# A change to a kernel

A Trainium2 kernel in raw Bass. Each change is traced through the code before it is run; then its result is given, and at the end why.

## The inputs

From the reference program:

~~~python
kernel_name = 'mk_cond_resid_d4_seqx_r4_8ca259'
~~~

The reference program's inputs, by name, type and shape:

~~~text
x: float32 [64, 64, 512]
itok_B_0_3: int32 [64]
itok_B_0_6: int32 [64]
itok_B_0_7: int32 [64]
itok_B_1_198: int32 [64]
L0_cond_W_base: float32 [512, 512]
L0_cond_Wt: float32 [512, 512]
L0_cond_A: float32 [4, 16, 512]
L0_cond_B_w: float32 [4, 512, 16]
L0_cond_Wp: float32 [512, 512]
L0_cond_scaling: float32 [4]
L1_cond_W: float32 [512, 512]
L1_cond_A: float32 [8, 16, 512]
L1_cond_Bm: float32 [8, 512, 16]
L1_cond_scalings: float32 [8]
L2_cond_weights: float32 [8, 64, 64]
L3_cond_weights: float32 [200, 64, 64]
~~~

## The kernel

This version passes the check below. Parts that the changes do not touch are left out, as marked.

~~~python
from contextlib import ExitStack
import concourse.bass as bass
from concourse import mybir
ALU = mybir.AluOpType
ACT = mybir.ActivationFunctionType
F32 = mybir.dt.float32
F32R = mybir.dt.float32r
I32 = mybir.dt.int32
PART = 128
BATCH = 64
SEQ = 64
D = 512
RANK = 16
E0 = 4
E1 = 8
E2 = 8
E3 = 200
KC = D // PART
PAIRS = BATCH * SEQ // PART
QUAD = 4
QUADS = PAIRS // QUAD
EARLY_W3 = 25
# ... lines 23 to 25 left out
ZR = 4 * RANK
def p_slot(i):
    return QUAD * (i & 1)
def wait(eng, sem, value):
    if not isinstance(value, int) or value > 0:
        eng.wait_ge(sem, value)
def build(nc, x, e0_ids, e1_ids, e2_ids, e3_ids, w_base, w_t, a0, b0, w_p, s0, w1, a1, b1, s1, w2, w3, out):
    ctx = ExitStack()
    with ctx:
        def sb(name, shape, dt=F32, of=ctx):
            return of.enter_context(nc.sbuf_tensor(name, shape, dt))
        def sem(name):
            return ctx.enter_context(nc.semaphore(name))
        v_table = nc.dram_tensor("v_table", [T0_ROWS + R1, 2 * D], F32, kind="Internal").ap()
        ident = sb("ident", [PART, PART])
        ident2 = sb("ident2", [PART, SEQ])
# ... lines 42 to 48 left out
        w3_rows = sb("w3_rows", [PART, PAIRS], I32)
        first = ExitStack()
        w1_sb = sb("w1_sb", [PART, KC, D], of=first)
        wp_sb = sb("wp_sb", [PART, KC, D], of=first)
        first.close()
        g01 = sb("g01", [PART, 2, KC, D], F32R)
        second = ExitStack()
        wb_sb = sb("wb_sb", [PART, KC, D], of=second)
        wt_sb = sb("wt_sb", [PART, KC, D], of=second)
        second.close()
        xh = [sb(f"xh{n}", [PART, D], F32R) for n in range(2)]
        xl = [sb(f"xl{n}", [PART, D], F32R) for n in range(2)]
        y_rest = [sb(f"y_rest{n}", [PART, D]) for n in range(2)]
        u_sel = [sb(f"u_sel{n}", [PART, KC, 2, ZR], F32R) for n in range(2)]
        third = ExitStack()
        wpT = sb("wpT", [PART, 2, KC, D], F32R, of=third)
        third.close()
        t0_parts = sb("t0_parts", [PART, E1 // 2, 2, D], F32R, of=third)
        third.close()
        o_sb = sb("o_sb", [PART, QUAD, D])
        yy = [sb(f"yy{n}", [PART, KC, 2, PART], F32R) for n in range(2)]
# ... lines 70 to 94 left out
        u_tab = sb("u_tab", [PART, 2, KC, E0 + E1, RANK], F32R)
        w2T = sb("w2T", [PART, E2, SEQ])
        w3_all = sb("w3_all", [PART, PAIRS, SEQ])
        p_mix = sb("p_mix", [PART, 2 * QUAD, 2, PART], F32R)
        w2_diag = [sb(f"w2_diag{u}", [PART, PART]) for u in range(QUAD)]
        x_raw = sb("x_raw", [PART, QUAD, D])
        z = [sb(f"z{n}", [PART, PART], F32R) for n in range(2)]
        z_part = sb("z_part", [PART, 2, PART])
        v_sel = [sb(f"v_sel{u}", [PART, 2, D], F32R) for u in range(QUAD)]
        y_ps = [ctx.enter_context(nc.psum_tensor(f"y_ps{n}", [PART, 2 * D], F32)) for n in range(2)]
        o_ps = [ctx.enter_context(nc.psum_tensor(f"o_ps{n}", [PART, D], F32)) for n in range(2)]
        z_ps = ctx.enter_context(nc.psum_tensor("z_ps", [PART, D], F32))
        p_ps = ctx.enter_context(nc.psum_tensor("p_ps", [PART, D], F32))
        bank = [y_ps[0][:, 0:D], y_ps[0][:, D:], y_ps[1][:, 0:D], y_ps[1][:, D:],
                o_ps[0][:, :], o_ps[1][:, :], z_ps[:, :], p_ps[:, :]]
        ones_set = sem("ones_set")
        ident_set = sem("ident_set")
        ident2_set = sem("ident2_set")
        zero_set = sem("zero_set")
        ids_in, e3_in = sem("ids_in"), sem("e3_in")
        a1_in, w1_in, wb_in = sem("a1_in"), sem("w1_in"), sem("wb_in")
# ... lines 116 to 122 left out
        setup_ps = sem("setup_ps")
        setup_act = sem("setup_act")
        setup_dve = sem("setup_dve")
        table_out = sem("table_out")
        iota_set, code_step, code_set, rows_set = sem("iota_set"), sem("code_step"), sem("code_set"), sem("rows_set")
        w2_placed = sem("w2_placed")
        p_done, ph_set, pl_set = sem("p_done"), sem("ph_set"), sem("pl_set")
        x_in = [sem(f"x_in{h}") for h in range(2)]
        xh_set, xl_set = sem("xh_set"), sem("xl_set")
        y_done, yh_set, yl_set = sem("y_done"), sem("yh_set"), sem("yl_set")
        rest_set = sem("rest_set")
        z_rest, z_rest2 = sem("z_rest"), sem("z_rest2")
        u_placed = sem("u_placed")
        z_done, zh_set, zl_set = sem("z_done"), sem("zh_set"), sem("zl_set")
        v_in = [sem(f"v_in{u}") for u in range(QUAD)]
        v_twice = sem("v_twice")
# ... lines 139 to 143 left out
        ORDER = {"wpT_0": 0, "wpT_1": 1, "wpT_2": 2, "wpT_3": 3, "v0": 4, "a1T": 1, "g1_0": 5, "v0T": 2,
# ... lines 145 to 147 left out
        ACT_STEPS = ["wpT_0", "b0_high", "wpT_1", "wpT_2", "wpT_3", "v0", "a1T", "g1_0", "v0T", "g1_1",
# ... lines 149 to 151 left out
        DVE_STEPS = ["wpT_0", "wpT_1", "wpT_2", "wpT_3", "b0_low", "a1T", "v0T", "g1_0", "g1_1",
# ... lines 153 to 155 left out
        ACT_DONE = {name: n + 1 for n, name in enumerate(ACT_STEPS)}
        DVE_DONE = {name: n + 1 for n, name in enumerate(DVE_STEPS)}
        place = {name: n for n, name in enumerate(ORDER)}
        def bank_of(name):
            return bank[ORDER[name]]
        block = ctx.enter_context(nc.Block())
        @block.sync
        def _(sp):
# ... lines 164 to 172 left out
            sp.dma_start(a1_sb[:, :], a1.rearrange("f r d -> (f r) d")).then_inc(a1_in, 16)
            sp.dma_start(wb_sb[:, :, :], w_base.rearrange("(c p) d -> p c d", p=PART)).then_inc(wb_in, 16)
            sp.dma_start(b1_sb[:, :, :, :], b1.rearrange("e (p s) r -> p e s r", s=KC)).then_inc(b1_in, 16)
            sp.dma_start(s1_sb[:, :], s1.partition_broadcast(PART)).then_inc(b1_in, 16)
            sp.dma_start(a0_sb[:, :], a0.rearrange("e r d -> (e r) d")).then_inc(a0_in, 16)
            sp.dma_start(w2_sb[:, :, :], w2.rearrange("(n g) c d -> (g c) n d", g=2)).then_inc(w2_in, 16)
            sp.dma_start(wt_sb[:, :, :], w_t.rearrange("(c p) d -> p c d", p=PART)).then_inc(wt_in, 16)
            def load(i, h):
                wait(sp, xl_set, QUAD * (i - 1) + 2 * h + 2)
                sp.dma_start(x_raw[:, 2 * h:2 * h + 2, :],
                             x_rows[:, bass.ds(QUAD * i + 2 * h, 2), :]).then_inc(x_in[h], 16)
            def store_last(u):
                sp.wait_ge(o_set, QUAD * (QUADS - 1) + u + 1)
                sp.dma_start(out_rows[:, PAIRS - QUAD + u, :], o_sb[:, u, :]).then_inc(o_out[u // 2], 16)
            def store(i, h):
                sp.wait_ge(o_set, QUAD * i + 2 * h + 2)
                sp.dma_start(out_rows[:, bass.ds(QUAD * i + 2 * h, 2), :],
                             o_sb[:, 2 * h:2 * h + 2, :]).then_inc(o_out[h], 16)
            for h in range(2):
                load(0, h)
            def fetch_v(i, u):
                wait(sp, o_done, QUAD * (i - 1) + u + 1)
                code = sp.value_load(ef_code[0:1, bass.ds(QUAD * i + u, 1)], min_val=0, max_val=(E0 * E1) ** 2 - 1)
                for b in range(2):
                    ef = (code >> (5 * b)) & (E0 * E1 - 1)
                    f = (code >> (5 * b + 2)) & (E1 - 1)
                    for part, row in ((0, ef * RANK), (1, f * RANK + T0_ROWS)):
                        to = 32 * b + 16 * part
                        sp.dma_start(v_sel[u][to:to + RANK, :, :].rearrange("p h d -> p (h d)").bitcast(F32),
                                     v_table[bass.ds(row, RANK), :]).then_inc(v_in[u], 16)
            sp.wait_ge(setup_dve, DVE_DONE["v1_low"])
            sp.dma_start(v_table[T0_ROWS:, :],
# ... lines 205 to 207 left out
                sp.dma_start(v_table[PART * n:PART * n + PART, :],
                             t0_parts[:, n, :, :].rearrange("p h d -> p (h d)").bitcast(F32)).then_inc(table_out, 16)
            sp.wait_ge(table_out, 16 * (1 + E1 // 2))
            sp.wait_ge(zero_set, 7 + QUAD)
            sp.wait_ge(code_set, 1)
            for u in range(QUAD):
                fetch_v(0, u)
            def turn(i):
                for h in range(2):
                    load(i + 1, h)
                    store(i, h)
                    for u in range(2 * h, 2 * h + 2):
                        fetch_v(i + 1, u)
# ... lines 221 to 228 left out
        def _(pool):
            nc.gpsimd.memset(ident[:, :], 0.0).then_inc(ones_set, 1)
            nc.gpsimd.iota(lane[:, :], pattern=[[0, PAIRS]], base=0, channel_multiplier=1).then_inc(iota_set, 1)
            nc.gpsimd.memset(owner[:, :], 1.0).then_inc(ones_set, 1)
            pool.wait_ge(ones_set, 2)
            nc.gpsimd.affine_select(out=ident[:, :], in_=ident[:, :], compare_op=ALU.not_equal, fill=1.0,
                                    base=0, pattern=[[-1, PART]], channel_multiplier=1).then_inc(ident_set, 1)
            nc.gpsimd.affine_select(out=owner[:, :], in_=owner[:, :], compare_op=ALU.is_ge, fill=0.0,
                                    base=0, pattern=[[-RANK, E1]], channel_multiplier=1).then_inc(ones_set, 1)
            pool.wait_ge(ones_set, 3)
            nc.gpsimd.affine_select(out=owner[:, :], in_=owner[:, :], compare_op=ALU.is_ge, fill=0.0,
                                    base=RANK - 1, pattern=[[RANK, E1]], channel_multiplier=-1).then_inc(ident_set, 1)
            for t in w2_diag:
                nc.gpsimd.memset(t[:, :], 0.0).then_inc(zero_set, 1)
            for t in z:
                nc.gpsimd.memset(t[:, :].bitcast(F32), 0.0).then_inc(zero_set, 1)
            nc.gpsimd.memset(p_mix[:, :, :, :].bitcast(F32), 0.0).then_inc(zero_set, 1)
            def gather_w3(pairs):
                for j in pairs:
                    pool.indirect_dma_start(
                        out=w3_all[:, j, :], out_offset=None, in_=w3_flat,
                        in_offset=bass.IndirectOffsetOnAxis(ap=w3_rows[:, j:j + 1], axis=0)
                    ).then_inc(w3_in[min(j // QUAD, 2)], 16)
            def place_u(i, u):
                code = pool.value_load(ef_code[0:1, bass.ds(QUAD * i + u, 1)], min_val=0, max_val=(E0 * E1) ** 2 - 1)
                for b in range(2):
                    for part, e in ((0, (code >> (5 * b)) & (E0 - 1)), (1, ((code >> (5 * b + 2)) & (E1 - 1)) + E0)):
                        col = 32 * b + 16 * part
                        nc.gpsimd.tensor_copy(
                            u_sel[u % 2][:, :, :, col:col + RANK],
                            u_tab[:, :, :, bass.ds(e, 1), :].rearrange("p h k a r -> p k h (a r)")
                        ).then_inc(u_placed, 1)
# ... lines 261 to 263 left out
            for k in range(KC):
                blk = wb_sb[:, k, PART * k:PART * k + PART]
                nc.gpsimd.tensor_tensor(blk, blk, ident[:, :], ALU.add).then_inc(wb_plus, 1)
            for t in v_sel:
                nc.gpsimd.memset(t[:, 1, :].bitcast(F32), 0.0).then_inc(zero_set, 1)
            gather_w3(range(QUAD, EARLY_W3))
            pool.wait_ge(code_set, 1)
# ... lines 271 to 273 left out
            gather_w3(range(EARLY_W3, PAIRS))
            def turn(i, last=False):
                for u in range(QUAD):
                    if not (last and u >= 2):
                        pool.wait_ge(z_done, QUAD * i + u + 1)
                        place_u(i + (u + 2) // QUAD, (u + 2) % QUAD)
# ... lines 280 to 284 left out
        def _(act):
            def read(name, dst, src):
                act.wait_ge(setup_ps, place[name] + 1)
                nc.scalar.activation(dst, src, ACT.Copy).then_inc(setup_act, 1)
            def read_table(name, first_e, heads, src):
                read(name, u_tab[:, 0, :, first_e:first_e + heads, :].rearrange("p k e r -> p k (e r)"),
                     src.rearrange("p (k r) -> p k r", k=KC))
            def high(dst, src):
                nc.scalar.activation(dst, src, ACT.Copy).then_inc(setup_act, 1)
            for s in range(KC):
                read(f"wpT_{s}", wpT[:, 0, s, :], bank_of(f"wpT_{s}"))
                if s == 0:
                    act.wait_ge(b_scaled, 1)
                    high(b0_by[:, 0, :, :, :], b0_now[:, :, :, :])
            read("v0", v0[:, :], bank_of("v0")[0:R0, :])
            read("a1T", a1T[:, 0, :, :].rearrange("p k r -> p (k r)"), bank_of("a1T"))
            for k in range(KC):
                read(f"g1_{k}", g1[:, 0, k, :], bank_of(f"g1_{k}"))
                if k == 0:
                    read("v0T", v0T[:, 0, :, :, :], bank_of("v0T")[:, 0:KC * R0].rearrange("p (k r) -> p k r", k=KC)
                         .unsqueeze(2).to_broadcast([PART, KC, 2, R0]))
            act.wait_ge(wb_plus, KC)
            for h in range(2):
                high(wb[:, 0, 2 * h:2 * h + 2, :], wb_sb[:, 2 * h:2 * h + 2, :])
            read("a0T", a0T[:, 0, :, :].rearrange("p k r -> p (k r)"), bank_of("a0T")[:, 0:KC * R0])
            act.wait_ge(setup_dve, DVE_DONE["cross"])
            high(cross[:, 0, :, :], cross_all[:, :, :])
            read("v1", v1[:, :].rearrange("p (n s) -> p s n", s=KC),
                 bank_of("v1").rearrange("p (s n) -> p s n", s=KC))
            act.wait_ge(setup_act, ACT_DONE["v1"])
            high(v1_parts[:, 0, :], v1[:, :])
            act.wait_ge(wt_in, 16)
            high(wt[:, 0, :, :], wt_sb[:, :, :])
            read("v0g1", v0g1[:, :], bank_of("v0g1"))
            read("gu1T", gu1T[:, :], bank_of("gu1T"))
            read("g01_0", g01[:, 0, 0, :], bank_of("g01_0"))
            for n in range(E1 // 2):
                act.wait_ge(setup_dve, DVE_DONE[f"t0_{n}"])
                high(t0_parts[:, n, 0, :], t0_sum[:, n % 2, :])
            read_table("gu1", E0, E1, bank_of("gu1"))
            read("u0T", u0T[:, :], bank_of("u0T")[0:R0, :])
            read("g01_1", g01[:, 0, 1, :], bank_of("g01_1"))
            read_table("u0", 0, E0, bank_of("u0")[:, 0:KC * R0])
            read("g01_2", g01[:, 0, 2, :], bank_of("g01_2"))
            def split_x(i, u):
                i, u = i + u // QUAD, u % QUAD
                act.wait_ge(x_in[u // 2], 16 * (i + 1))
                wait(act, y_done, QUAD * i + u - 1)
                nc.scalar.activation(xh[u % 2][:, :], x_raw[:, u, :], ACT.Copy).then_inc(xh_set, 1)
            def high_y(i, u):
                i, u = i + u // QUAD, u % QUAD
                act.wait_ge(y_done, QUAD * i + u + 1)
                wait(act, o_done, QUAD * i + u - 1)
                nc.scalar.activation(yy[u % 2][:, :, 0, :],
                                     y_ps[u % 2][:, :].rearrange("p (k h t) -> p h k t", k=KC, h=2)[:, 0],
                                     ACT.Copy).then_inc(yh_set, 1)
            def high_p(i):
                act.wait_ge(p_done, i + 1)
                wait(act, y_done, QUAD * (i - 1))
                for b in range(2):
                    rows = slice(SEQ * b, SEQ * b + SEQ)
                    nc.scalar.activation(p_mix[rows, bass.ds(p_slot(i), QUAD), 0, rows],
                                         p_ps[rows, 0:QUAD * SEQ].rearrange("p (n d) -> p n d", d=SEQ),
                                         ACT.Copy).then_inc(ph_set, 1)
            def double_v(i, u):
                i, u = i + u // QUAD, u % QUAD
                act.wait_ge(v_in[u], 64 * (i + 1))
                wait(act, o_done, QUAD * (i - 1) + u + 1)
                nc.scalar.activation(v_sel[u][ZR:, 0, :], v_sel[u][0:ZR, 0, :].bitcast(F32),
                                     ACT.Copy).then_inc(v_twice, 1)
            def copy_out(i, u):
                act.wait_ge(o_done, QUAD * i + u + 1)
                wait(act, o_out[u // 2], 16 * i)
                nc.scalar.activation(o_sb[:, u, :], o_ps[u % 2][:, :], ACT.Copy).then_inc(o_set, 1)
            def step(i, u, last):
                high_y_due = not (last and u == QUAD - 1)
                if high_y_due:
                    high_y(i, u + 1)
                act.wait_ge(z_done, QUAD * i + u + 1)
                wait(act, o_done, QUAD * i + u - 1)
                for b in range(2):
                    rows, toks = slice(ZR // 2 * b, ZR // 2 * b + ZR // 2), slice(SEQ * b, SEQ * b + SEQ)
                    nc.scalar.activation(z[u % 2][rows, toks], z_ps[rows, toks], ACT.Copy).then_inc(zh_set, 1)
                if not (last and u >= QUAD - 2):
                    split_x(i, u + 2)
                if u == 1 and not last:
                    high_p(i + 1)
                if high_y_due:
                    double_v(i, u + 1)
                copy_out(i, u)
            act.wait_ge(zero_set, 7 + QUAD)
            act.wait_ge(setup_dve, DVE_DONE["wt_low"])
            high_p(0)
            split_x(0, 0)
            split_x(0, 1)
            read("g01_3", g01[:, 0, 3, :], bank_of("g01_3"))
            act.wait_ge(table_out, 16 * (1 + E1 // 2))
            high_y(0, 0)
            double_v(0, 0)
            for u in range(QUAD):
                step(0, u, False)
            with act.Fori(1, QUADS - 1) as i:
                for u in range(QUAD):
# ... lines 388 to 391 left out
        def _(dve):
            def link(ins):
                steps[0] += 1
                ins.then_inc(code_step, 1)
                dve.wait_ge(code_step, steps[0])
# ... lines 397 to 408 left out
            def scale(n, b_in, b_sb, b_by, s_sb):
                dve.wait_ge(b_in, 32)
                nc.vector.tensor_tensor(b_by[:, :, :, :].rearrange("p s e r -> p e s r"), b_sb[:, :, :, :],
                                        s_sb[:, :].unsqueeze(2).unsqueeze(3).to_broadcast([PART, n, KC, RANK]),
                                        ALU.mult).then_inc(b_scaled, 1)
            def read(name, dst, src, in1, op):
                dve.wait_ge(setup_ps, place[name] + 1)
                nc.vector.tensor_tensor(dst, src, in1, op).then_inc(setup_dve, 1)
            def low(dst, src, high, ready):
                dve.wait_ge(setup_act, ACT_DONE[ready])
                nc.vector.tensor_tensor(dst, src, high.bitcast(F32), ALU.subtract).then_inc(setup_dve, 1)
            def read_low(name, dst, src, high):
                dve.wait_ge(setup_act, ACT_DONE[name])
                read(name, dst, src, high.bitcast(F32), ALU.subtract)
            def read_low_table(name, first_e, heads, src):
                now = u_tab[:, :, :, first_e:first_e + heads, :].rearrange("p h k e r -> p h k (e r)")
                read_low(name, now[:, 1], src.rearrange("p (k r) -> p k r", k=KC), now[:, 0])
# ... lines 426 to 431 left out
            for k in range(KC):
                blk = w1_sb[:, k, PART * k:PART * k + PART]
                nc.vector.tensor_tensor(blk, blk, ident[:, :], ALU.add).then_inc(w1_plus, 1)
            for b in range(2):
                half = slice(SEQ * b, SEQ * b + SEQ)
                nc.vector.tensor_copy(ident2[half, :], ident[half, half]).then_inc(ident2_set, 1)
            read_low("a1T", a1T[:, 1, :, :].rearrange("p k r -> p (k r)"), bank_of("a1T"),
                     a1T[:, 0, :, :].rearrange("p k r -> p (k r)"))
# ... lines 440 to 474 left out
            for n in range(E1 // 2):
                if n >= 2:
                    dve.wait_ge(setup_dve, DVE_DONE[f"t0_{n - 2}_low"])
                read(f"t0_{n}", t0_sum[:, n % 2, :], bank_of(f"t0_{n}"), v0g1[:, :], ALU.add)
                if n > 0:
                    low(t0_parts[:, n - 1, 1, :], t0_sum[:, (n - 1) % 2, :], t0_parts[:, n - 1, 0, :],
                        f"t0_{n - 1}_high")
            low(t0_parts[:, n, 1, :], t0_sum[:, n % 2, :], t0_parts[:, n, 0, :], f"t0_{n}_high")
            def split_x(i, u):
                i, u = i + u // QUAD, u % QUAD
                dve.wait_ge(xh_set, QUAD * i + u + 1)
                wait(dve, y_done, QUAD * i + u - 1)
                nc.vector.tensor_tensor(xl[u % 2][:, :], x_raw[:, u, :], xh[u % 2][:, :].bitcast(F32),
                                        ALU.subtract).then_inc(xl_set, 1)
            def low_y(i, u):
                i, u = i + u // QUAD, u % QUAD
                dve.wait_ge(yh_set, QUAD * i + u + 1)
                wait(dve, o_done, QUAD * i + u - 1)
                y = y_ps[u % 2][:, :].rearrange("p (k h t) -> p h k t", k=KC, h=2)
                rest = y_rest[u % 2][:, :].rearrange("p (k t) -> p k t", k=KC)
                nc.vector.tensor_tensor(rest, y[:, 0], yy[u % 2][:, :, 0, :].bitcast(F32),
                                        ALU.subtract).then_inc(rest_set, 1)
                dve.wait_ge(rest_set, QUAD * i + u + 1)
                nc.vector.tensor_tensor(yy[u % 2][:, :, 1, :], y[:, 1], rest, ALU.add).then_inc(yl_set, 1)
            def low_z(i, u):
                half = ZR // 2
                for b in range(2):
                    rows, toks = slice(half * b, half * b + half), slice(SEQ * b, SEQ * b + SEQ)
                    nc.vector.tensor_tensor(z_part[ZR + half * b:ZR + half * (b + 1), 0, toks], z_ps[rows, toks],
                                            z[u % 2][rows, toks].bitcast(F32), ALU.subtract).then_inc(z_rest, 1)
                for b in range(2):
                    rows, small = slice(half * b, half * b + half), slice(ZR + half * b, ZR + half * b + half)
                    toks = slice(SEQ * b, SEQ * b + SEQ)
                    dve.wait_ge(z_rest, 2 * (QUAD * i + u) + b + 1)
                    nc.vector.tensor_tensor(z_part[small, 1, toks], z_ps[small, toks], z_part[small, 0, toks],
                                            ALU.add).then_inc(z_rest2, 1)
                for b in range(2):
                    rows, small = slice(half * b, half * b + half), slice(ZR + half * b, ZR + half * b + half)
                    toks = slice(SEQ * b, SEQ * b + SEQ)
                    dve.wait_ge(z_rest2, 2 * (QUAD * i + u) + b + 1)
                    nc.vector.tensor_tensor(z[u % 2][small, toks], z_ps[rows, PART + SEQ * b:PART + SEQ * b + SEQ],
                                            z_part[small, 1, toks], ALU.add).then_inc(zl_set, 1)
            def low_p(i):
                dve.wait_ge(ph_set, 2 * (i + 1))
                wait(dve, y_done, QUAD * (i - 1))
                for b in range(2):
                    rows = slice(SEQ * b, SEQ * b + SEQ)
                    now = p_mix[rows, bass.ds(p_slot(i), QUAD), :, rows].rearrange("p n h d -> p h n d")
                    nc.vector.tensor_tensor(now[:, 1],
                                            p_ps[rows, 0:QUAD * SEQ].rearrange("p (n d) -> p n d", d=SEQ),
                                            now[:, 0].bitcast(F32), ALU.subtract).then_inc(pl_set, 1)
            def add_w3(i):
                if isinstance(i, int) and i < 2:
                    dve.wait_ge(w3_in[i], 16 * QUAD)
                else:
                    dve.wait_ge(w3_in[2], 16 * (PAIRS - 2 * QUAD))
                w = w3_all[:, bass.ds(QUAD * i, QUAD), :]
                nc.vector.tensor_tensor(w, w, ident2[:, :].unsqueeze(1).to_broadcast([PART, QUAD, SEQ]),
                                        ALU.add).then_inc(w3_plus, 1)
            def load_g(i):
                return dve.value_load(g_code[0:1, bass.ds(i, 1)], min_val=0, max_val=E2 ** (2 * QUAD) - 1)
            def place_w2(i, code, pairs):
                wait(dve, p_done, i)
                for u in pairs:
                    for b in range(2):
                        g = (code >> (3 * (2 * u + b))) & (E2 - 1)
                        rows = slice(SEQ * b, SEQ * b + SEQ)
                        nc.vector.tensor_copy(w2_diag[u][rows, rows],
                                              w2T[rows, bass.ds(g, 1), :].rearrange("p a c -> p (a c)")
                                              ).then_inc(w2_placed, 1)
            def turn(i, last=False):
                if not last:
                    add_w3(i + 1)
                    code = load_g(i + 1)
                for u in range(QUAD):
                    if not last and u < 2:
                        place_w2(i + 1, code, range(2 * u, 2 * u + 2))
                    if not (last and u == QUAD - 1):
                        low_y(i, u + 1)
                    dve.wait_ge(zh_set, 2 * (QUAD * i + u + 1))
                    low_z(i, u)
                    if not (last and u >= QUAD - 2):
                        split_x(i, u + 2)
                    if u == 1 and not last:
                        low_p(i + 1)
            dve.wait_ge(ident2_set, 2)
            add_w3(0)
            dve.wait_ge(zero_set, 7)
            dve.wait_ge(setup_dve, DVE_DONE["w2T"])
            dve.wait_ge(code_set, 1)
            place_w2(0, load_g(0), range(QUAD))
            read_low_table("gu1", E0, E1, bank_of("gu1"))
            read_low("g01_1", g01[:, 1, 1, :], bank_of("g01_1"), g01[:, 0, 1, :])
            read_low_table("u0", 0, E0, bank_of("u0")[:, 0:KC * R0])
            read_low("g01_2", g01[:, 1, 2, :], bank_of("g01_2"), g01[:, 0, 2, :])
            low_p(0)
            split_x(0, 0)
            split_x(0, 1)
            read_low("g01_3", g01[:, 1, 3, :], bank_of("g01_3"), g01[:, 0, 3, :])
            low_y(0, 0)
            turn(0)
            with dve.Fori(1, QUADS - 1) as i:
                turn(i)
            turn(QUADS - 1, last=True)
        @block.tensor
        def _(pe):
            def free_bank(name):
                last = None
                for before in list(ORDER)[:place[name]]:
                    if ORDER[before] == ORDER[name]:
                        last = before
                if last in ACT_DONE:
                    pe.wait_ge(setup_act, ACT_DONE[last])
                if last in DVE_DONE:
                    pe.wait_ge(setup_dve, DVE_DONE[last])
            def mm(dst, lhsT, rhs, start, stop):
                return nc.tensor.matmul(dst, lhsT, rhs, start=start, stop=stop)
            def product(dst, lhsT, rhs, chunks=KC):
                for k in range(chunks):
                    for a, b in ((0, 0), (0, 1), (1, 0)):
                        last = mm(dst, lhsT(a, k), rhs(b, k), k == 0 and a == b == 0, k == chunks - 1 and a == 1)
                return last
            def flip(name, src, chunks, rows=PART):
                for k in range(chunks):
                    last = nc.tensor.transpose(bank_of(name)[:, rows * k:rows * k + rows],
                                               src[:, PART * k:PART * k + PART], ident[0:rows, 0:rows])
                last.then_inc(setup_ps, 1)
            def g01_rows(t):
                free_bank(f"g01_{t}")
                product(bank_of(f"g01_{t}"), lambda a, k: wb[:, a, k, PART * t:PART * t + PART],
                        lambda b, k: g1[:, b, k, :]).then_inc(setup_ps, 1)
            def keep_warm(count):
                for _ in range(count):
                    nc.tensor.transpose(p_ps[:, 0:PART], ident[:, :], ident[:, :])
# ... lines 609 to 677 left out
            pe.wait_ge(setup_act, ACT_DONE["u0T"])
            flip("u0", u0T, KC, R0)
            g01_rows(2)
            def token_mix(i):
                pe.wait_ge(w2_placed, 2 * QUAD * (i + 1))
                pe.wait_ge(w3_plus, i + 1)
                wait(pe, pl_set, 2 * i)
                for u in range(QUAD):
                    last = mm(p_ps[:, SEQ * u:SEQ * u + SEQ], w2_diag[u][:, :],
                              w3_all[:, bass.ds(QUAD * i + u, 1), :].rearrange("p a d -> p (a d)"), True, True)
                last.then_inc(p_done, 1)
            def mix(i, u):
                i, u = i + u // QUAD, u % QUAD
                pe.wait_ge(xl_set, QUAD * i + u + 1)
                wait(pe, yl_set, QUAD * i + u - 1)
                if u == 0:
                    pe.wait_ge(pl_set, 2 * (i + 1))
                both = p_mix[:, bass.ds(p_slot(i) + u, 1), :, :].rearrange("p a h d -> p (a h d)")
                for k in range(KC):
                    at = 2 * PART * k
                    cols = slice(PART * k, PART * k + PART)
                    mm(y_ps[u % 2][:, at:at + 2 * PART], xh[u % 2][:, cols], both, True, False)
                    last = mm(y_ps[u % 2][:, at:at + PART], xl[u % 2][:, cols],
                              p_mix[:, bass.ds(p_slot(i) + u, 1), 0, :].rearrange("p a d -> p (a d)"), False, True)
                last.then_inc(y_done, 1)
            def step(i, u, last):
                if not (last and u == QUAD - 1):
                    mix(i, u + 1)
                n = u % 2
                pe.wait_ge(yl_set, QUAD * i + u + 1)
                pe.wait_ge(u_placed, 4 * (QUAD * i + u + 1))
                wait(pe, zl_set, 2 * (QUAD * i + u))
                for k in range(KC):
                    done = mm(z_ps[:, 0:2 * PART], u_sel[n][:, k, :, :].rearrange("p h r -> p (h r)"),
                              yy[n][:, k, :, :].rearrange("p h t -> p (h t)"), k == 0, k == KC - 1)
                done.then_inc(z_done, 1)
                if u == 1 and not last:
                    token_mix(i + 1)
                wait(pe, o_set, QUAD * i + u - 1)
                for k in range(KC):
                    mm(o_ps[n][:, :], yy[n][:, k, 0, :], g01[:, 0, k, :], k == 0, False)
                    mm(o_ps[n][:, :], yy[n][:, k, 0, :], g01[:, 1, k, :], False, False)
                    mm(o_ps[n][:, :], yy[n][:, k, 1, :], g01[:, 0, k, :], False, False)
                pe.wait_ge(zl_set, 2 * (QUAD * i + u + 1))
                pe.wait_ge(v_twice, QUAD * i + u + 1)
                mm(o_ps[n][:, :], z[n][:, :], v_sel[u][:, 0, :], False, False)
                mm(o_ps[n][:, :], z[n][:, :], v_sel[u][:, 1, :], False, True).then_inc(o_done, 1)
            pe.wait_ge(setup_act, ACT_DONE["u0T"])
            token_mix(0)
            g01_rows(3)
            pe.wait_ge(setup_dve, DVE_DONE["u0"])
            mix(0, 0)
# ... lines 730 to 737 left out
_INS = ['x', 'itok_B_0_3', 'itok_B_0_6', 'itok_B_0_7', 'itok_B_1_198',
        'L0_cond_W_base', 'L0_cond_Wt', 'L0_cond_A', 'L0_cond_B_w', 'L0_cond_Wp', 'L0_cond_scaling',
        'L1_cond_W', 'L1_cond_A', 'L1_cond_Bm', 'L1_cond_scalings', 'L2_cond_weights', 'L3_cond_weights']
def kernel(**inputs):
# ... lines 742 to 747 left out
    for name in _INS:
        a = _np.ascontiguousarray(inputs[name])
        arrays[f"in_{name}_dram"] = a
        args.append(nc.dram_tensor(f"in_{name}_dram", a.shape, _mybir.dt.from_np(a.dtype), kind="ExternalInput").ap())
    args.append(nc.dram_tensor("out_dram", (BATCH, SEQ, D), F32, kind="ExternalOutput").ap())
# ... lines 753 to 756 left out
~~~

## The check

Each version is built for the chip and then run in the instruction-level simulator with its race detector on. The run must end, and the outputs must be finite and agree with the reference within bounds. A version can fail by a data race, a semaphore race, a deadlock, NaN or inf, wrong values, a read of memory that it has not written, or a refusal by the build. The simulator fills memory that was never written with NaN and refuses most reads of bytes that still belong to an earlier tile.

## Change 1, to the kernel above

~~~diff
--- before.py
+++ after.py
@@ -52,13 +52,8 @@
         wp_sb = sb("wp_sb", [PART, KC, D], of=first)
         first.close()
         g01 = sb("g01", [PART, 2, KC, D], F32R)
-        second = ExitStack()
-        wb_sb = sb("wb_sb", [PART, KC, D], of=second)
-        wt_sb = sb("wt_sb", [PART, KC, D], of=second)
-        second.close()
-        xh = [sb(f"xh{n}", [PART, D], F32R) for n in range(2)]
-        xl = [sb(f"xl{n}", [PART, D], F32R) for n in range(2)]
-        y_rest = [sb(f"y_rest{n}", [PART, D]) for n in range(2)]
+        wb_sb = sb("wb_sb", [PART, KC, D])
+        wt_sb = sb("wt_sb", [PART, KC, D])
         u_sel = [sb(f"u_sel{n}", [PART, KC, 2, ZR], F32R) for n in range(2)]
         third = ExitStack()
         wpT = sb("wpT", [PART, 2, KC, D], F32R, of=third)
@@ -95,17 +90,19 @@
         u_tab = sb("u_tab", [PART, 2, KC, E0 + E1, RANK], F32R)
         w2T = sb("w2T", [PART, E2, SEQ])
         w3_all = sb("w3_all", [PART, PAIRS, SEQ])
-        p_mix = sb("p_mix", [PART, 2 * QUAD, 2, PART], F32R)
-        w2_diag = [sb(f"w2_diag{u}", [PART, PART]) for u in range(QUAD)]
+        p_mix = sb("p_mix", [PART, 2 * QUAD, PART])
+        w2_sel = sb("w2_sel", [PART, QUAD, SEQ])
+        w3_now = sb("w3_now", [PART, QUAD, SEQ])
         x_raw = sb("x_raw", [PART, QUAD, D])
         z = [sb(f"z{n}", [PART, PART], F32R) for n in range(2)]
         z_part = sb("z_part", [PART, 2, PART])
         v_sel = [sb(f"v_sel{u}", [PART, 2, D], F32R) for u in range(QUAD)]
-        y_ps = [ctx.enter_context(nc.psum_tensor(f"y_ps{n}", [PART, 2 * D], F32)) for n in range(2)]
+        y_ps = [ctx.enter_context(nc.psum_tensor(f"y_ps{n}", [PART, D], F32)) for n in range(2)]
+        spare_ps = [ctx.enter_context(nc.psum_tensor(f"spare_ps{n}", [PART, D], F32)) for n in range(2)]
         o_ps = [ctx.enter_context(nc.psum_tensor(f"o_ps{n}", [PART, D], F32)) for n in range(2)]
         z_ps = ctx.enter_context(nc.psum_tensor("z_ps", [PART, D], F32))
         p_ps = ctx.enter_context(nc.psum_tensor("p_ps", [PART, D], F32))
-        bank = [y_ps[0][:, 0:D], y_ps[0][:, D:], y_ps[1][:, 0:D], y_ps[1][:, D:],
+        bank = [y_ps[0][:, :], spare_ps[0][:, :], y_ps[1][:, :], spare_ps[1][:, :],
                 o_ps[0][:, :], o_ps[1][:, :], z_ps[:, :], p_ps[:, :]]
         ones_set = sem("ones_set")
         ident_set = sem("ident_set")
@@ -126,11 +123,9 @@
         table_out = sem("table_out")
         iota_set, code_step, code_set, rows_set = sem("iota_set"), sem("code_step"), sem("code_set"), sem("rows_set")
         w2_placed = sem("w2_placed")
-        p_done, ph_set, pl_set = sem("p_done"), sem("ph_set"), sem("pl_set")
+        p_done, p_set = sem("p_done"), sem("p_set")
         x_in = [sem(f"x_in{h}") for h in range(2)]
-        xh_set, xl_set = sem("xh_set"), sem("xl_set")
         y_done, yh_set, yl_set = sem("y_done"), sem("yh_set"), sem("yl_set")
-        rest_set = sem("rest_set")
         z_rest, z_rest2 = sem("z_rest"), sem("z_rest2")
         u_placed = sem("u_placed")
         z_done, zh_set, zl_set = sem("z_done"), sem("zh_set"), sem("zl_set")
@@ -178,7 +173,7 @@
             sp.dma_start(w2_sb[:, :, :], w2.rearrange("(n g) c d -> (g c) n d", g=2)).then_inc(w2_in, 16)
             sp.dma_start(wt_sb[:, :, :], w_t.rearrange("(c p) d -> p c d", p=PART)).then_inc(wt_in, 16)
             def load(i, h):
-                wait(sp, xl_set, QUAD * (i - 1) + 2 * h + 2)
+                wait(sp, y_done, QUAD * (i - 1) + 2 * h + 2)
                 sp.dma_start(x_raw[:, 2 * h:2 * h + 2, :],
                              x_rows[:, bass.ds(QUAD * i + 2 * h, 2), :]).then_inc(x_in[h], 16)
             def store_last(u):
@@ -208,7 +203,7 @@
                 sp.dma_start(v_table[PART * n:PART * n + PART, :],
                              t0_parts[:, n, :, :].rearrange("p h d -> p (h d)").bitcast(F32)).then_inc(table_out, 16)
             sp.wait_ge(table_out, 16 * (1 + E1 // 2))
-            sp.wait_ge(zero_set, 7 + QUAD)
+            sp.wait_ge(zero_set, 3 + QUAD)
             sp.wait_ge(code_set, 1)
             for u in range(QUAD):
                 fetch_v(0, u)
@@ -238,11 +233,9 @@
             pool.wait_ge(ones_set, 3)
             nc.gpsimd.affine_select(out=owner[:, :], in_=owner[:, :], compare_op=ALU.is_ge, fill=0.0,
                                     base=RANK - 1, pattern=[[RANK, E1]], channel_multiplier=-1).then_inc(ident_set, 1)
-            for t in w2_diag:
-                nc.gpsimd.memset(t[:, :], 0.0).then_inc(zero_set, 1)
             for t in z:
                 nc.gpsimd.memset(t[:, :].bitcast(F32), 0.0).then_inc(zero_set, 1)
-            nc.gpsimd.memset(p_mix[:, :, :, :].bitcast(F32), 0.0).then_inc(zero_set, 1)
+            nc.gpsimd.memset(p_mix[:, :, :], 0.0).then_inc(zero_set, 1)
             def gather_w3(pairs):
                 for j in pairs:
                     pool.indirect_dma_start(
@@ -326,26 +319,21 @@
             read("g01_1", g01[:, 0, 1, :], bank_of("g01_1"))
             read_table("u0", 0, E0, bank_of("u0")[:, 0:KC * R0])
             read("g01_2", g01[:, 0, 2, :], bank_of("g01_2"))
-            def split_x(i, u):
-                i, u = i + u // QUAD, u % QUAD
-                act.wait_ge(x_in[u // 2], 16 * (i + 1))
-                wait(act, y_done, QUAD * i + u - 1)
-                nc.scalar.activation(xh[u % 2][:, :], x_raw[:, u, :], ACT.Copy).then_inc(xh_set, 1)
             def high_y(i, u):
                 i, u = i + u // QUAD, u % QUAD
                 act.wait_ge(y_done, QUAD * i + u + 1)
                 wait(act, o_done, QUAD * i + u - 1)
                 nc.scalar.activation(yy[u % 2][:, :, 0, :],
-                                     y_ps[u % 2][:, :].rearrange("p (k h t) -> p h k t", k=KC, h=2)[:, 0],
+                                     y_ps[u % 2][:, :].rearrange("p (k t) -> p k t", k=KC),
                                      ACT.Copy).then_inc(yh_set, 1)
-            def high_p(i):
-                act.wait_ge(p_done, i + 1)
+            def copy_p(i):
+                act.wait_ge(p_done, 2 * QUAD * (i + 1))
                 wait(act, y_done, QUAD * (i - 1))
                 for b in range(2):
                     rows = slice(SEQ * b, SEQ * b + SEQ)
-                    nc.scalar.activation(p_mix[rows, bass.ds(p_slot(i), QUAD), 0, rows],
+                    nc.scalar.activation(p_mix[rows, bass.ds(p_slot(i), QUAD), rows],
                                          p_ps[rows, 0:QUAD * SEQ].rearrange("p (n d) -> p n d", d=SEQ),
-                                         ACT.Copy).then_inc(ph_set, 1)
+                                         ACT.Copy).then_inc(p_set, 1)
             def double_v(i, u):
                 i, u = i + u // QUAD, u % QUAD
                 act.wait_ge(v_in[u], 64 * (i + 1))
@@ -357,26 +345,21 @@
                 wait(act, o_out[u // 2], 16 * i)
                 nc.scalar.activation(o_sb[:, u, :], o_ps[u % 2][:, :], ACT.Copy).then_inc(o_set, 1)
             def step(i, u, last):
-                high_y_due = not (last and u == QUAD - 1)
-                if high_y_due:
-                    high_y(i, u + 1)
                 act.wait_ge(z_done, QUAD * i + u + 1)
                 wait(act, o_done, QUAD * i + u - 1)
                 for b in range(2):
                     rows, toks = slice(ZR // 2 * b, ZR // 2 * b + ZR // 2), slice(SEQ * b, SEQ * b + SEQ)
                     nc.scalar.activation(z[u % 2][rows, toks], z_ps[rows, toks], ACT.Copy).then_inc(zh_set, 1)
-                if not (last and u >= QUAD - 2):
-                    split_x(i, u + 2)
-                if u == 1 and not last:
-                    high_p(i + 1)
-                if high_y_due:
+                if u == 2 and not last:
+                    copy_p(i + 1)
+                if not (last and u == QUAD - 1):
+                    high_y(i, u + 1)
+                if not (last and u == QUAD - 1):
                     double_v(i, u + 1)
                 copy_out(i, u)
-            act.wait_ge(zero_set, 7 + QUAD)
+            act.wait_ge(zero_set, 3 + QUAD)
             act.wait_ge(setup_dve, DVE_DONE["wt_low"])
-            high_p(0)
-            split_x(0, 0)
-            split_x(0, 1)
+            copy_p(0)
             read("g01_3", g01[:, 0, 3, :], bank_of("g01_3"))
             act.wait_ge(table_out, 16 * (1 + E1 // 2))
             high_y(0, 0)
@@ -480,22 +463,12 @@
                     low(t0_parts[:, n - 1, 1, :], t0_sum[:, (n - 1) % 2, :], t0_parts[:, n - 1, 0, :],
                         f"t0_{n - 1}_high")
             low(t0_parts[:, n, 1, :], t0_sum[:, n % 2, :], t0_parts[:, n, 0, :], f"t0_{n}_high")
-            def split_x(i, u):
-                i, u = i + u // QUAD, u % QUAD
-                dve.wait_ge(xh_set, QUAD * i + u + 1)
-                wait(dve, y_done, QUAD * i + u - 1)
-                nc.vector.tensor_tensor(xl[u % 2][:, :], x_raw[:, u, :], xh[u % 2][:, :].bitcast(F32),
-                                        ALU.subtract).then_inc(xl_set, 1)
             def low_y(i, u):
                 i, u = i + u // QUAD, u % QUAD
                 dve.wait_ge(yh_set, QUAD * i + u + 1)
                 wait(dve, o_done, QUAD * i + u - 1)
-                y = y_ps[u % 2][:, :].rearrange("p (k h t) -> p h k t", k=KC, h=2)
-                rest = y_rest[u % 2][:, :].rearrange("p (k t) -> p k t", k=KC)
-                nc.vector.tensor_tensor(rest, y[:, 0], yy[u % 2][:, :, 0, :].bitcast(F32),
-                                        ALU.subtract).then_inc(rest_set, 1)
-                dve.wait_ge(rest_set, QUAD * i + u + 1)
-                nc.vector.tensor_tensor(yy[u % 2][:, :, 1, :], y[:, 1], rest, ALU.add).then_inc(yl_set, 1)
+                nc.vector.tensor_tensor(yy[u % 2][:, :, 1, :], y_ps[u % 2][:, :].rearrange("p (k t) -> p k t", k=KC),
+                                        yy[u % 2][:, :, 0, :].bitcast(F32), ALU.subtract).then_inc(yl_set, 1)
             def low_z(i, u):
                 half = ZR // 2
                 for b in range(2):
@@ -514,52 +487,39 @@
                     dve.wait_ge(z_rest2, 2 * (QUAD * i + u) + b + 1)
                     nc.vector.tensor_tensor(z[u % 2][small, toks], z_ps[rows, PART + SEQ * b:PART + SEQ * b + SEQ],
                                             z_part[small, 1, toks], ALU.add).then_inc(zl_set, 1)
-            def low_p(i):
-                dve.wait_ge(ph_set, 2 * (i + 1))
-                wait(dve, y_done, QUAD * (i - 1))
-                for b in range(2):
-                    rows = slice(SEQ * b, SEQ * b + SEQ)
-                    now = p_mix[rows, bass.ds(p_slot(i), QUAD), :, rows].rearrange("p n h d -> p h n d")
-                    nc.vector.tensor_tensor(now[:, 1],
-                                            p_ps[rows, 0:QUAD * SEQ].rearrange("p (n d) -> p n d", d=SEQ),
-                                            now[:, 0].bitcast(F32), ALU.subtract).then_inc(pl_set, 1)
             def add_w3(i):
                 if isinstance(i, int) and i < 2:
                     dve.wait_ge(w3_in[i], 16 * QUAD)
                 else:
                     dve.wait_ge(w3_in[2], 16 * (PAIRS - 2 * QUAD))
-                w = w3_all[:, bass.ds(QUAD * i, QUAD), :]
-                nc.vector.tensor_tensor(w, w, ident2[:, :].unsqueeze(1).to_broadcast([PART, QUAD, SEQ]),
+                wait(dve, p_done, 2 * QUAD * i)
+                nc.vector.tensor_tensor(w3_now[:, :, :], w3_all[:, bass.ds(QUAD * i, QUAD), :], ident2[:, :].unsqueeze(1).to_broadcast([PART, QUAD, SEQ]),
                                         ALU.add).then_inc(w3_plus, 1)
             def load_g(i):
                 return dve.value_load(g_code[0:1, bass.ds(i, 1)], min_val=0, max_val=E2 ** (2 * QUAD) - 1)
             def place_w2(i, code, pairs):
-                wait(dve, p_done, i)
+                wait(dve, p_done, 2 * QUAD * i)
                 for u in pairs:
                     for b in range(2):
                         g = (code >> (3 * (2 * u + b))) & (E2 - 1)
                         rows = slice(SEQ * b, SEQ * b + SEQ)
-                        nc.vector.tensor_copy(w2_diag[u][rows, rows],
+                        nc.vector.tensor_copy(w2_sel[rows, u, :],
                                               w2T[rows, bass.ds(g, 1), :].rearrange("p a c -> p (a c)")
                                               ).then_inc(w2_placed, 1)
             def turn(i, last=False):
-                if not last:
-                    add_w3(i + 1)
-                    code = load_g(i + 1)
                 for u in range(QUAD):
-                    if not last and u < 2:
-                        place_w2(i + 1, code, range(2 * u, 2 * u + 2))
+                    dve.wait_ge(zh_set, 2 * (QUAD * i + u + 1))
+                    low_z(i, u)
                     if not (last and u == QUAD - 1):
                         low_y(i, u + 1)
-                    dve.wait_ge(zh_set, 2 * (QUAD * i + u + 1))
-                    low_z(i, u)
-                    if not (last and u >= QUAD - 2):
-                        split_x(i, u + 2)
-                    if u == 1 and not last:
-                        low_p(i + 1)
+                    if u == 0 and not last:
+                        add_w3(i + 1)
+                        code = load_g(i + 1)
+                    if u < 2 and not last:
+                        place_w2(i + 1, code, range(2 * u, 2 * u + 2))
             dve.wait_ge(ident2_set, 2)
             add_w3(0)
-            dve.wait_ge(zero_set, 7)
+            dve.wait_ge(zero_set, 3)
             dve.wait_ge(setup_dve, DVE_DONE["w2T"])
             dve.wait_ge(code_set, 1)
             place_w2(0, load_g(0), range(QUAD))
@@ -567,9 +527,6 @@
             read_low("g01_1", g01[:, 1, 1, :], bank_of("g01_1"), g01[:, 0, 1, :])
             read_low_table("u0", 0, E0, bank_of("u0")[:, 0:KC * R0])
             read_low("g01_2", g01[:, 1, 2, :], bank_of("g01_2"), g01[:, 0, 2, :])
-            low_p(0)
-            split_x(0, 0)
-            split_x(0, 1)
             read_low("g01_3", g01[:, 1, 3, :], bank_of("g01_3"), g01[:, 0, 3, :])
             low_y(0, 0)
             turn(0)
@@ -678,27 +635,26 @@
             pe.wait_ge(setup_act, ACT_DONE["u0T"])
             flip("u0", u0T, KC, R0)
             g01_rows(2)
-            def token_mix(i):
+            def token_ready(i):
                 pe.wait_ge(w2_placed, 2 * QUAD * (i + 1))
                 pe.wait_ge(w3_plus, i + 1)
-                wait(pe, pl_set, 2 * i)
+                wait(pe, p_set, 2 * i)
+            def token_mix(i):
                 for u in range(QUAD):
-                    last = mm(p_ps[:, SEQ * u:SEQ * u + SEQ], w2_diag[u][:, :],
-                              w3_all[:, bass.ds(QUAD * i + u, 1), :].rearrange("p a d -> p (a d)"), True, True)
-                last.then_inc(p_done, 1)
+                    for b in range(2):
+                        rows = slice(SEQ * b, SEQ * b + SEQ)
+                        mm(p_ps[rows, SEQ * u:SEQ * u + SEQ], w2_sel[rows, u, :], w3_now[rows, u, :],
+                           True, True).then_inc(p_done, 1)
             def mix(i, u):
                 i, u = i + u // QUAD, u % QUAD
-                pe.wait_ge(xl_set, QUAD * i + u + 1)
+                pe.wait_ge(x_in[u // 2], 16 * (i + 1))
                 wait(pe, yl_set, QUAD * i + u - 1)
                 if u == 0:
-                    pe.wait_ge(pl_set, 2 * (i + 1))
-                both = p_mix[:, bass.ds(p_slot(i) + u, 1), :, :].rearrange("p a h d -> p (a h d)")
+                    pe.wait_ge(p_set, 2 * (i + 1))
                 for k in range(KC):
-                    at = 2 * PART * k
                     cols = slice(PART * k, PART * k + PART)
-                    mm(y_ps[u % 2][:, at:at + 2 * PART], xh[u % 2][:, cols], both, True, False)
-                    last = mm(y_ps[u % 2][:, at:at + PART], xl[u % 2][:, cols],
-                              p_mix[:, bass.ds(p_slot(i) + u, 1), 0, :].rearrange("p a d -> p (a d)"), False, True)
+                    last = mm(y_ps[u % 2][:, cols], x_raw[:, u, cols],
+                              p_mix[:, bass.ds(p_slot(i) + u, 1), :].rearrange("p a d -> p (a d)"), True, True)
                 last.then_inc(y_done, 1)
             def step(i, u, last):
                 if not (last and u == QUAD - 1):
@@ -706,12 +662,14 @@
                 n = u % 2
                 pe.wait_ge(yl_set, QUAD * i + u + 1)
                 pe.wait_ge(u_placed, 4 * (QUAD * i + u + 1))
+                if u == 2 and not last:
+                    token_ready(i + 1)
                 wait(pe, zl_set, 2 * (QUAD * i + u))
                 for k in range(KC):
                     done = mm(z_ps[:, 0:2 * PART], u_sel[n][:, k, :, :].rearrange("p h r -> p (h r)"),
                               yy[n][:, k, :, :].rearrange("p h t -> p (h t)"), k == 0, k == KC - 1)
                 done.then_inc(z_done, 1)
-                if u == 1 and not last:
+                if u == 2 and not last:
                     token_mix(i + 1)
                 wait(pe, o_set, QUAD * i + u - 1)
                 for k in range(KC):
@@ -723,6 +681,7 @@
                 mm(o_ps[n][:, :], z[n][:, :], v_sel[u][:, 0, :], False, False)
                 mm(o_ps[n][:, :], z[n][:, :], v_sel[u][:, 1, :], False, True).then_inc(o_done, 1)
             pe.wait_ge(setup_act, ACT_DONE["u0T"])
+            token_ready(0)
             token_mix(0)
             g01_rows(3)
             pe.wait_ge(setup_dve, DVE_DONE["u0"])
~~~

### Trace

1. Hunks, in order.
 - Allocation: `wb_sb`, `wt_sb` become permanent; `xh`, `xl`, `y_rest` go.
 - `p_mix` loses its high/low axis and becomes F32; `w2_diag` is replaced by `w2_sel` and `w3_now`; `y_ps[n]` shrinks to one bank, beside `spare_ps[n]`; `bank` is rebuilt.
 - Semaphores `ph_set`, `pl_set`, `xh_set`, `xl_set`, `rest_set` go; `p_set` arrives.
 - Sync: `load` waits on `y_done`; the zero threshold becomes 3 + QUAD.
 - Pool: four memsets go.
 - ACT: `split_x` goes, `high_p` becomes `copy_p` (at u == 2), and z is copied before `high_y`.
 - DVE: `split_x` and `low_p` go; `low_y` is one instruction; `add_w3` writes `w3_now`; `turn` is reordered.
 - PE: `token_ready` is split from `token_mix`; the mixes use F32 operands; `p_done` rises 8 per quad.

2. Space per partition. Before, `wb_sb` and `wt_sb` (8192 B each, 16384) lay under `xh` 4096, `xl` 4096, `y_rest` 4096 and `u_sel` 4096, exactly 16384. After, it is 16384 + 4096 = 20480, growth 4096. `p_mix` goes from 8192 to 4096. `w2_diag` 2048 becomes `w2_sel` 1024 + `w3_now` 1024. The net change is 0, leaving aside overlays in lines 70 to 94 (left out). PSUM: 2 + 2 + 2 + 1 + 1 = 8 banks. Space is unchanged.

3. Could the new addresses overlay a live buffer? `wb_sb` and `wt_sb` now share with nothing, so `u_sel` loses an overlay. The third region (`wpT`, `t0_parts`, then `o_sb`, `yy`) is the same: ACT still waits `table_out` 80 before `high_y(0, 0)`. Stacks in lines 70 to 94 are left out. `w3_all`, `p_mix`, `z` and `x_raw` are all written early in both versions, and a 4096 B relative shift among them cannot be judged further.

4. zero_set count. Pool gives z 2, `p_mix` 1, `v_sel` 4: total 7 = 3 + QUAD. DVE waits 3, sync and ACT wait 7. `w2_sel` needs no zeros: its two 64-row halves are fully written by `place_w2`. `w3_now` is fully written by `add_w3`. `p_mix` diagonal blocks are written by `copy_p`, the others are zero. Counts agree.

5. Operands of `token_mix`. lhsT `w2_sel[rows, u, :]` is 64 x 64, rhs `w3_now[rows, u, :]` 64 x 64, both F32 at the same partitions 0 or 64; the output is at partitions 0 or 64, columns 64u to 64u+63. Start partitions 0/64 are legal tile positions. Is there a row-tile collision in `p_ps`? The Trainium skill's PSUM page measures the collision for two row tiles in one bank x quadrant. Here b = 0 writes quadrants 0-1 and b = 1 quadrants 2-3. Its quotation of the tiling guide is broader (different row tiles must not use one bank at once), but the same page says each bank of each partition is a separate RAM. Disjoint partitions close this with a small residue.
 Accumulation: every matmul is start and stop, so a later start clears only bits, not data.

6. `mix`. lhsT `x_raw[:, u, cols]` and rhs `p_mix` slot are both F32, N = 128, four column blocks fill 512 fp32 = one bank, each a complete group. `high_y` reads "p (k t) -> p k t", the matching layout. `low_y` subtracts the high part: one PSUM input, the other in SBUF. Product layout into `yy` is unchanged. The values are right.

7. Token buffers, i = 0. `add_w3(0)` has no p_done wait, PE waits w2_placed 8 and w3_plus 1, then p_done reaches 8. `copy_p(0)` waits 8 and gives p_set 2. In `turn(0)`, `add_w3(1)` waits p_done 8 before overwriting `w3_now`, and `place_w2(1)` waits 8 likewise. PE `step(0, 2)` waits w2_placed 16, w3_plus 2, p_set 2, then writes `p_ps`. Middle i = 4: `add_w3(5)` waits 40, which `token_mix(4)` ends at. Last quad, i = 7: `not last` is false, so no token work. The matmuls complete in program order, so the threshold means what it says.

8. `p_mix` slots. `copy_p(i + 1)` waits y_done 4i, so all mixes of quad i - 1 have read the slot being rewritten. `mix(i + 1, 0)` waits p_set 2(i + 2). Both orders are held.

9. `x_raw` reuse. `load(i + 1, h)` waits y_done 4i + 2h + 2, i.e. pairs through u = 2h + 1 are read. For h = 0, i = 0: 2; h = 1: 4. `mix(i, u)` waits x_in[u // 2] at 16(i + 1), and the next load on that semaphore cannot be issued before its reader finished, so increments do not mix.

10. `y_ps` and `z`. `mix(i, u)` waits yl_set 4i + u - 1, the low read of pair u - 2, itself after yh_set. `low_z` waits zh_set for both halves; ACT gave those only after o_done 4i + u - 1, so z is free. `z_ps` is rewritten after zl_set 2(4i + u). The new order leaves no reader uncovered.

11. Deadlock at PE `step(i, 2)`? Its `token_ready` needs DVE through u = 1: low_z(1), low_y(2), place_w2. low_y(2) needs high_y(2) in ACT step 1, after z_done(1); it needs y_done from `mix(i, 2)`, issued at the start of PE step 1, and o_done 4i + 1 from step 0. None depends on PE step 2. ACT step 2 waits z_done(2), then copy_p needs p_done from the `token_mix` right after. high_y(3) has its mix already. PE step 3's `mix(i + 1, 0)` needs p_set and x_in[0], both supplied earlier. PE's o_done for u needs `double_v(i, u)`, issued in ACT step u - 1 before `copy_out`. No cycle.

12. Setup to loop. Removing the xl_set wait drops an order: `mix(0, 0)` was behind DVE's g01_2 read. Now the DVE cover is `pe.wait_ge(setup_dve, DVE_DONE["u0"])`, and on ACT p_set 2, issued after g01_2's ACT read. If g01_2 lived in bank 0, DVE could still be reading while PE writes. Its bank is in `ORDER` lines 145 to 147, left out; waits in 730 to 737, before `mix(0, 1)`, are also left out. The explicit u0 wait stands just where y_ps[0] is first written, and would be redundant under the old xl_set wait, so it fits a last tenant that DVE reads no later than u0 as the one to guard. z_ps and o_ps are behind yl_set 1, after all DVE setup reads. This stays open but leans safe.

13. DVE neighbours: `low_y` no longer has a dependent pair; `add_w3` inputs both start at partition 0; `w3_all` is no longer modified in place. The high read of `yy` is behind yh_set. These close.

14. Every visible hand-over is covered. The riskiest access is `mix(0, 0)` into y_ps[0], held by the `DVE_DONE["u0"]` wait; after it comes the rewrite of `w3_now`, held by `wait(dve, p_done, 2 * QUAD * i)`. The forecast is a pass, with the remaining doubt a data race on a setup bank.

Verdict before the run: it passes the check (chance of passing: 83 in 100).

### Result

The version passed the check. It also gave the right result on a Trainium2 chip.

## Why change 1 passed

A near version failed with a data race:

~~~text
RaceCondition: Single-core race (core 0)
WRITE(wpT) without proper synchronization with prior op WRITE(wb_sb) that updates wb_in to 16, but this WRITE only waited on wb_in >= 0. The prior op is SDMA packets on HWDGE queue of SP (qSPDynamicHW) engines 0,1,2,3,4,5,6,7,8,9,10,11,12,13,14,15 (#10 on engine 0).
Prior Instruction I-62 :  SP DMACopy out=[dt.float32@wb_sb_set:[[2048, 128], [512, 4], [1, 512]]] in=[dt.float32@in_L0_cond_W_base_dram_set:[[512, 128], [65536, 4], [1, 512]]] queue=qSPDynamicHW mode=Copy oob_is_err=True cce_op=AluOpType.bypass single_packet=False ant_dge_precooked=True  update:S[wb_in]+=16
[cut]
~~~

From that version to this one:

~~~diff
--- before.py
+++ after.py
@@ -53,8 +53,6 @@
         first.close()
         g01 = sb("g01", [PART, 2, KC, D], F32R)
-        second = ExitStack()
-        wb_sb = sb("wb_sb", [PART, KC, D], of=second)
-        wt_sb = sb("wt_sb", [PART, KC, D], of=second)
-        second.close()
+        wb_sb = sb("wb_sb", [PART, KC, D])
+        wt_sb = sb("wt_sb", [PART, KC, D])
         u_sel = [sb(f"u_sel{n}", [PART, KC, 2, ZR], F32R) for n in range(2)]
         third = ExitStack()
~~~

The easiest place to break was the SBUF overlay, because removing `xh`, `xl` and `y_rest` also removes its padding. In the starting kernel `second.close()` frees 16384 B per partition. `xh`, `xl`, `y_rest` and `u_sel`, 4096 B each, refill exactly that, so `wpT` starts past both weights.

With those three gone and the scope kept, `u_sel` fills only 4096 B. `wpT` (16384 B) then covers the last 4096 B of `wb_sb` and all 8192 B of `wt_sb`. `wpT` is an early setup tile: ACT's first read fills `wpT[:, 0, s, :]` after `setup_ps` alone, while the SP queue is still loading `wb_sb`.

The near version's message names this pair: the write of `wpT` waited on `wb_in >= 0` against I-62, the DMA into `wb_sb`. The writing instruction is cut; likely it is an early `wpT` read.

The plain `wb_sb = sb("wb_sb", [PART, KC, D])` and the matching `wt_sb` line give both weights bytes that are never released. The deciding rule, from the code and the message, is that a closed scope hands its bytes to the next allocations, and here only a wait can order the old DMA on the SP queue before the write of `wpT`. The growth of 4096 B is offset by `p_mix`, which shrinks from 8192 to 4096 B.

The trace in hindsight. The forecast was right. The recounts hold: 16384 B refilled exactly in step 2, zero_set 7, `p_done` 8 and 40, `w2_placed` 16. Steps 2 and 3 came closest: they gave the exact refill and said the weights "now share with nothing". They did not draw the consequence that shrinking the refill under a kept scope would slide `wpT` onto weights still loading, and step 14 ranked `mix(0, 0)` riskiest instead. Step 12 rested on left-out lines (`ORDER` and the waits before `mix(0, 1)`) and on a guess about the last tenant; the result shows no race there in the simulator, without showing the bank map. Step 3 left the overlays of the left-out allocations open, and step 5 a residue on row tiles. The chip run gave the right result but proves neither rule.

To carry over. When a change deletes tiles allocated after a closed scope, add up the bytes that still refill it and see which later tile slides onto the freed buffers; check that tile's first write for a wait on the old buffer's DMA and readers.
